# A change to a kernel

A Trainium2 kernel in Tile. Each change is traced through the code before it is run; then its result is given, and at the end why.

## The inputs

The reference program's inputs, by name, type and shape:

~~~text
x: float32 [8, 256, 256]
ctx_1024: float32 [8, 77, 256]
fside_BxS2_0: float32 [8, 77]
mask_BxS2_bk0: bool [8, 77]
g_xattn: float32 [4]
g_ffn: float32 [4]
L0_xattn_Wq: float32 [256, 256]
L0_xattn_bq: float32 [256]
L0_xattn_Wk: float32 [256, 256]
L0_xattn_bk: float32 [256]
L0_xattn_Wv: float32 [256, 256]
L0_xattn_bv: float32 [256]
L0_ffn_gate_w: float32 [8, 256]
L0_ffn_gate_bias: float32 [8]
L0_ffn_w1: float32 [8, 256, 256]
L0_ffn_w3: float32 [8, 256, 256]
L0_ffn_w2: float32 [8, 256, 256]
L0_ffn_sw1: float32 [512, 256]
L0_ffn_sw3: float32 [512, 256]
L0_ffn_sw2: float32 [256, 512]
L1_xattn_Wq: float32 [256, 256]
L1_xattn_Wk: float32 [256, 256]
L1_xattn_Wv: float32 [256, 256]
L1_xattn_Wo: float32 [256, 256]
L1_ffn_centroids: float32 [8, 256]
L1_ffn_ln_g: float32 [8, 256]
L1_ffn_ln_b: float32 [8, 256]
L1_ffn_w1: float32 [8, 256, 1024]
L1_ffn_b1: float32 [8, 1024]
L1_ffn_w2: float32 [8, 1024, 256]
L1_ffn_b2: float32 [8, 256]
L2_xattn_ln_x_g: float32 [256]
L2_xattn_ln_x_b: float32 [256]
L2_xattn_ln_l_g: float32 [256]
L2_xattn_ln_l_b: float32 [256]
L2_xattn_q_gamma: float32 [64]
L2_xattn_k_gamma: float32 [64]
L2_xattn_W_q: float32 [256, 256]
L2_xattn_W_kv: float32 [256, 512]
L2_xattn_W_out: float32 [256, 256]
L2_xattn_b_out: float32 [256]
L2_ffn_Ws1: float32 [256, 128]
L2_ffn_Ws2: float32 [128, 256]
L2_ffn_W1: float32 [8, 256, 128]
L2_ffn_W2: float32 [8, 128, 256]
L2_ffn_Wr: float32 [256, 8]
L3_xattn_Wq: float32 [256, 256]
L3_xattn_bq: float32 [256]
L3_xattn_Wkv: float32 [256, 512]
L3_xattn_bkv: float32 [512]
L3_xattn_Wp: float32 [256, 256]
L3_xattn_bp: float32 [256]
L3_ffn_Wg: float32 [256, 8]
L3_ffn_bg: float32 [8]
L3_ffn_We: float32 [8, 256, 256]
L3_ffn_be: float32 [8, 256]
~~~

## The kernel

This version passes the check below. Parts that the changes do not touch are left out, as marked.

~~~python
from contextlib import ExitStack
import concourse.bass as bass
import concourse.tile as tile
from concourse import mybir
from concourse.masks import make_identity
from concourse._compat import with_exitstack
F32 = mybir.dt.float32
F32R = mybir.dt.float32r
BF16 = mybir.dt.bfloat16
I32 = mybir.dt.int32
AF = mybir.ActivationFunctionType
ALU = mybir.AluOpType
AX = mybir.AxisListType
P = 128
B, S, S2, D = 8, 256, 77, 256
NT = B * S // P
E = 8
# ... lines 18 to 22 left out
TILES1 = NT + E - 1
TILES2 = 2 * NT + E - 1
NB = 4
TB = NT // NB
# ... lines 27 to 37 left out
for _name, _w in (
    ("g", 8), ("L0_gbias", 8), ("L3_bg", 8), ("L0_bv", 256), ("L2_bout", 256), ("L2_qg", 64),
    ("L2_kg", 64), ("L3_bv", 256), ("L3_bp", 256), ("fill", NT), ("page", 2 * E * E),
# ... lines 41 to 45 left out
BUFS = {
    "fTh": 2, "fTl": 2, "fx": 1, "xn": 2, "xTh": 2, "xTl": 2, "qh": 2, "ql": 2, "kdh": 2, "kdl": 2, "sp": 2, "pT": 2,
    "a": 2, "b": 3, "w": 4, "wah": 1, "wal": 1, "R": 1, "o": 2, "oTh": 2, "oTl": 2,
    "kb": 2,
}
def skewed(works, every=1, extra=()):
    live = []
    extra = list(extra)
    works = iter(works)
    more = True
    turn = 0
    while more or live or extra:
        if more and turn % every == 0:
            new = next(works, None)
            if new is None:
                more = False
            else:
                new = new if isinstance(new, list) else [new]
                live[:0] = new[:1]
                live += new[1:]
        turn += 1
        for w in list(live):
            if next(w, "end") == "end":
                live.remove(w)
        for w in list(extra):
            if next(w, "end") == "end":
                extra.remove(w)
def once(ready, work):
    while not ready():
        yield
    yield from work
# ... lines 77 to 79 left out
def tile_gated_blocks(ctx: ExitStack, tc: tile.TileContext, a, out):
    nc = tc.nc
    const = ctx.enter_context(tc.tile_pool(name="const", bufs=1))
    act = ctx.enter_context(tc.tile_pool(name="act", bufs=1))
    small = ctx.enter_context(tc.tile_pool(name="small", bufs=4))
# ... lines 85 to 91 left out
    def T(tag, shape, name, dt=F32):
        return act.tile(shape, dt, tag=tag, bufs=BUFS[tag], name=name)
    x = [const.tile([P, D], F32, tag=f"x{t}", name=f"x{t}") for t in range(NT)]
# ... lines 95 to 165 left out
    def normalize(src, dst, n, name, np_=P, twice=None, by_act=False):
# ... lines 167 to 172 left out
        def scaled(mul, add, d, s):
# ... lines 174 to 180 left out
            for j in range(n):
                if by_act:
                    nc.scalar.activation(
                        d(j), src(j), AF.Identity, bias=nb[:np_, j : j + 1],
# ... lines 185 to 273 left out
        py = one_bank(f"py_{name}_{t}")
        mm3(py[:, :D], list(zip(chunks((oh, ol), 0, P), chunks(w, 768, 1024))))
        add_scaled(t, py[:, :D], gate)
    def attention0(extra):
# ... lines 278 to 292 left out
        done = set()
        def work(b, got):
            qT = got["q"]
            ps = one_bank(f"s_L0_{b}")
            psv = ps[:, : 2 * S2].rearrange("p (j k) -> p j k", k=S2)
            for j in range(2):
                for c in range(2):
                    nc.tensor.matmul(
                        psv[:, j, :],
                        qT[:, c, j * P : (j + 1) * P],
                        kT[:, c, b * S2 : (b + 1) * S2],
                        start=(c == 0),
                        stop=(c == 1),
                    )
            m = small.tile([P, 16, 1], F32, tag="m", name=f"m_L0_{b}")
            first = nc.vector.tensor_reduce(m[:, :2, :], psv, AX.X, ALU.max).ins
            if not cleared:
                clear(first)
            sp = T("sp", [P, 2, S2], f"sp_L0_{b}")
            nc.vector.tensor_tensor(sp, psv, m[:, :2, :].to_broadcast([P, 2, S2]), ALU.subtract)
            yield
            pt = one_bank(f"spt_L0_{b}")
            for j in range(2):
                nc.tensor.transpose(pt[:S2, j * P : (j + 1) * P], sp[:, j, :], ident)
            pT = T("pT", [S2, 2 * P], f"pT_L0_{b}")
            nc.scalar.activation(pT, pt[:S2, : 2 * P], AF.Exp)
            yield
            for j in range(2):
                t = 2 * b + j
                av = one_bank(f"av_L0_{t}")
                nc.tensor.matmul(
                    av[:, : D + 1], pT[:, j * P : (j + 1) * P], v[:, b, :], start=True, stop=True
                )
                rec = small.tile([P, 1], F32, tag="rec0", name=f"rec_L0_{t}")
                nc.vector.reciprocal(rec, av[:, D : D + 1])
                nc.vector.tensor_scalar(rec, rec, gate, None, ALU.mult)
                add_scaled(t, av[:, :D], rec)
                done.add(t)
                yield
        def prepare(b, got):
            xn = norm_seq(b, "A0")
            yield
            xT = two_parts(transposed(xn, f"A0_{b}"), f"A0_{b}")
            yield
            qT = got["q"] = T("a", [P, 2, 256], f"qT_L0_{b}")
            pq = one_bank(f"pq_L0_{b}").rearrange("p (c q) -> p c q", c=2)
            for c in range(2):
                mm3(pq[:, c, :], list(zip(chunks(w, c * P, (c + 1) * P), chunks(xT, 0, 256))))
                nc.vector.tensor_scalar(qT[:, c, :], pq[:, c, :], col("L0_bq", c), None, ALU.add)
        def works():
            got = [{} for _ in range(B)]
            for n in range(B + 2):
                yield ([work(n - 2, got[n - 2])] if n > 1 else []) + (
                    [prepare(n, got[n])] if n < B else []
                )
        skewed(works(), 2, extra(done))
    def key_biases():
        src = T("b", [2, B * S2], "fside")
        nc.sync.dma_start(out=src, in_=a["fside"].partition_broadcast(2))
        kb = T("b", [2, B * S2], "kb", F32R)
        part = T("b", [2, B * S2], "fside_hi")
        nc.vector.tensor_copy(kb, src)
        nc.vector.tensor_scalar(part, f32(kb), ident[:2, 0:1], None, ALU.mult)
        nc.vector.tensor_tensor(src, src, f32(kb), ALU.subtract)
        nc.vector.scalar_tensor_tensor(kb, src, ident[:2, 1:2], part, ALU.mult, ALU.add)
        both = const.tile([2, P], F32R, tag="both", name="both")
        nc.vector.tensor_copy(both, ones[:2])
        return both, kb
    def attention16(layer, gate, kbias, vbias, qbias, key_bias, out_bias):
        L = f"L{layer}"
# ... lines 363 to 375 left out
        def put_keys(c, cs, pk):
# ... lines 377 to 380 left out
            else:
                nc.scalar.activation(h, pk, AF.Identity, bias=col(kbias, c))
# ... lines 383 to 417 left out
        done = set()
# ... lines 419 to 430 left out
        def work(t, got):
            q, kd = got["q"], got["kd"]
# ... lines 433 to 437 left out
            for c in range(2):
                for h in range(2):
# ... lines 440 to 447 left out
                    if key_bias is not None:
                        nc.tensor.matmul(ps, key_bias[0], got["kb"], start=False, stop=True)
# ... lines 450 to 476 left out
            for c in range(2):
                nc.tensor.matmul(
                    av[:, 136 * c : 136 * (c + 1)],
                    pT[: 8 * K1, 8 + c, :],
                    vr[: 8 * K1, b, 8 * c : 8 * c + 8, :].rearrange("p h d -> p (h d)"),
                    start=True, stop=True,
                )
                for g in range(4 * c, 4 * c + 4):
                    nc.tensor.matmul(
                        av[:, 34 * g : 34 * (g + 1)], pT[:, g, :], vp[:, b, g, :],
                        start=False, stop=True, skip_group_check=True,
                    )
                if c == 0:
# ... lines 490 to 496 stand in the diff
                    nc.gpsimd.tensor_tensor(x[t], x[t], out_bias, ALU.add)
            got["kd"] = block_keys(b)
            if key_bias is not None:
                kb = got["kb"] = T("kb", [2, 4 * S2], f"kb_{L}_{b}", F32R)
                nc.gpsimd.tensor_copy(
                    kb.rearrange("p (h k) -> p h k", k=S2),
                    f32(key_bias[1][:, b * S2 : (b + 1) * S2]).unsqueeze(1)
                    .to_broadcast([2, 4, S2]),
                )
            yield
            xT = two_parts(transposed(xn, f"A{layer}_{b}"), f"A{layer}_{b}")
            yield
            q = got["q"] = (
                T("qh", [P, 2, 256], f"qh_{L}_{b}", F32R),
                T("ql", [P, 2, 256], f"ql_{L}_{b}", F32R),
            )
            pq = one_bank(f"pq_{L}_{b}").rearrange("p (c q) -> p c q", c=2)
            for c in range(2):
                mm3(pq[:, c, :], list(zip(chunks(w, c * P, (c + 1) * P), chunks(xT, 0, 256))))
            if qbias is None:
                nc.scalar.copy(q[0], pq)
                lower(q[1], pq, q[0])
            else:
                for c in range(2):
                    nc.scalar.activation(
                        q[0][:, c, :], pq[:, c, :], AF.Identity, bias=qbias[:, c : c + 1]
                    )
                    nc.vector.scalar_tensor_tensor(
# ... lines 525 to 538 stand in the diff
            nc.gpsimd.tensor_tensor(
                ss[:np_, i : i + 16], ss[:np_, i : i + 16], half_down[:np_, :], ALU.pow
            )
    def attention2():
        w = attn_weights(2)
        gate = th[:, 2:3]
        bout = row("L2_bout")
        nc.vector.tensor_scalar(bout, bout, gate, None, ALU.mult)
        gam = const.tile([P, 1, 64], F32, tag="gam", name="gam")
        nc.vector.tensor_tensor(gam[:, 0, :], row("L2_qg"), row("L2_kg"), ALU.mult)
        nc.vector.tensor_scalar(gam, gam, 0.125, None, ALU.mult)
        R = T("R", [P, 6144], "R_L2")
# ... lines 551 to 561 left out
        for c in range(2):
            for n in range(2):
# ... lines 564 to 570 left out
                nc.scalar.activation(
                    cxT[:, c, n * half : (n + 1) * half], pt[:, :half],
                    AF.Identity, bias=col("L2_xb", c), scale=col("L2_xg", c),
# ... lines 574 to 586 left out
            sq = T("pT", [P, 256], f"sq_cx_{b}")
            nc.scalar.activation(sq[:S2], pk[:S2, :D], AF.Square)
            nc.vector.tensor_reduce(
                ssc[:S2, 4 * b : 4 * b + 4], sq[:S2].rearrange("p (h d) -> p h d", d=64),
                AX.X, ALU.add,
            )
        rms_scales(ssc, S2, 32)
        kcv = kc.rearrange("p b (h d) -> p (b h) d", d=64)
        nc.vector.tensor_tensor(
            kcv, kcv, ssc[:S2, :].unsqueeze(2).to_broadcast([S2, 32, 64]), ALU.mult
        )
        nc.vector.tensor_tensor(kcv, kcv, gam[:S2].to_broadcast([S2, 32, 64]), ALU.mult)
# ... lines 599 to 605 stand in the diff
                by_act=True,
            )
            for t in (2 * b, 2 * b + 1):
                nc.gpsimd.tensor_tensor(x[t], x[t], bout, ALU.add)
            yield
            pt = transposed(xn, f"A2_{b}")
            lnT = T("xn", [P, 2, 256], f"lnT_{b}")
            for c in range(2):
                nc.scalar.activation(
                    lnT[:, c, :], pt[:, c, :], AF.Identity,
                    bias=col("L2_lb", c), scale=col("L2_lg", c),
                )
# ... lines 618 to 624 left out
            nc.gpsimd.memset(vl[:, :, :, 64:65], 1.0)
            ss = small.tile([P, 2, 8], F32, tag="ssq", name=f"ss_{b}")
            for j in range(2):
                pq = one_bank(f"pq_L2_{b}_{j}")
                pv = one_bank(f"pv_L2_{b}_{j}")
                lj = chunks((lh, ll), j * P, (j + 1) * P)
                mm3(pq, list(zip(lj, chunks(w, 0, 512))))
                nc.scalar.copy(qk[:, j, :], pq)
                mm3(pv[:, :D], list(zip(lj, chunks(w, 512, 768))))
                nc.scalar.copy(vl[:, j, :, :64], pv[:, :D].rearrange("p (h d) -> p h d", d=64))
                sq = T("ql", [P, 512], f"sq_{b}_{j}")
                nc.gpsimd.tensor_tensor(sq, qk[:, j, :], qk[:, j, :], ALU.mult)
# ... lines 637 to 643 stand in the diff
                qk.rearrange("p j (h d) -> p (j h) d", d=64),
                qk.rearrange("p j (h d) -> p (j h) d", d=64),
                ss.rearrange("p j h -> p (j h)").unsqueeze(2).to_broadcast([P, 16, 64]), ALU.mult,
            )
            k = qk[:, :, D:].rearrange("p j (h d) -> p j h d", d=64)
            nc.gpsimd.tensor_tensor(
                k, k, gam.unsqueeze(1).to_broadcast([P, 2, 4, 64]), ALU.mult
            )
            qs = T("b", [P, 2, 4, P], f"qs_{b}", F32R)
            kh = T("a", [P, 2, 4, P], f"kh_{b}", F32R)
            kl = T("kdl", [P, 2, 256], f"kl_{b}", F32R)
            qv = qk[:, :, :D].rearrange("p j (g i d) -> p j g i d", i=2, d=64)
# ... lines 656 to 670 left out
            kb = kcz[:, b, :].rearrange("p (h d) -> p h d", d=64)
            for i in range(2):
                nc.scalar.copy(ckh[:, :, 64 * i : 64 * i + 64], kb)
            nc.vector.tensor_tensor(
                ckl.rearrange("p (h d) -> p h d", d=64), kb, f32(ckh[:, :, :64]), ALU.subtract
# ... lines 676 to 701 left out
            got["a"] = qT, kth, ktl, vl
        def work(t, got):
            qT, kth, ktl, vl = got["a"]
# ... lines 705 to 738 left out
            av = one_bank(f"av_L2_{t}")
            for h in range(4):
                for ck, (k0, kn) in enumerate(parts):
                    nc.tensor.matmul(
                        av[:, h * 65 : (h + 1) * 65],
                        pT[:kn, ck, h, :],
                        vc[:, b, h, :] if ck == 2 else vl[:, ck, h, :],
                        start=(ck == 0),
                        stop=(ck == 2),
                    )
                if h == 1:
# ... lines 750 to 769 stand in the diff
        bufs = {"route": 14, "gate": 2 * NB, "route1": 10}[tag]
        return small.tile([P, nt, n], F32, tag=tag, bufs=bufs, name=name)
    def route_logits(dst, xT, layer, name):
        pg = one_bank(f"pg_{name}")[:, : 2 * E].rearrange("p (t e) -> p t e", e=E)
        for j in range(2):
            for dc in range(2):
                nc.tensor.matmul(
                    pg[:, j, :], xT[:, dc, j * P : (j + 1) * P], gatew[:, layer, dc, :],
                    start=(dc == 0), stop=(dc == 1),
                )
        if layer < 3:
            nc.vector.tensor_copy(dst, pg)
# ... lines 782 to 787 left out
    def first_best(s, name):
# ... lines 789 to 791 left out
        hot = rt(f"hot_{name}", nt=nt)
        nc.vector.tensor_tensor(hot, s, over(best), ALU.is_equal)
        nc.vector.tensor_tensor(hot, hot, desc.to_broadcast([P, nt, E]), ALU.mult)
        place = rt(f"place_{name}", 1, nt)
        nc.vector.tensor_reduce(place, hot, AX.X, ALU.max)
        nc.vector.tensor_tensor(hot, hot, over(place), ALU.is_equal)
        return best, hot
# ... lines 799 to 816 left out
    class Slots:
        def __init__(self, ntiles, name):
            self.n, self.name = ntiles, name
            self.hb = small.tile([P, NT, E], BF16, tag="hb", bufs=1, name=f"hb_{name}")
# ... lines 821 to 824 left out
            self.new = small.tile([P, NB, E], F32, tag="new", bufs=1, name=f"new_{name}")
            self.edge = small.tile([P, NB, E], F32, tag="edge", bufs=1, name=f"edge_{name}")
        def block(self, k, hots):
            name = f"{self.name}_{k}"
            hb = self.hb
            mine = hb[:, k * TB : (k + 1) * TB, :]
# ... lines 831 to 835 left out
            rank = pr[:, : TB * E].rearrange("p (t e) -> p t e", e=E)
            total = pr[:, 256 : 256 + E]
            for j in range(TB):
                t = k * TB + j
# ... lines 840 to 844 left out
            for i in range((k + 1) * TB):
                nc.tensor.matmul(
                    total, ones, hb[:, i, :], start=(i == 0), stop=(i == (k + 1) * TB - 1)
                )
            full = small.tile([P, E, NT], F32, tag="full", bufs=1, name=f"full_{name}")
            nc.vector.tensor_tensor(
                full, total.unsqueeze(2).to_broadcast([P, E, NT]),
                row("fill").unsqueeze(1).to_broadcast([P, E, NT]), ALU.is_gt,
            )
            nc.vector.tensor_reduce(self.has[:, k + 1, :].unsqueeze(2), full, AX.X, ALU.add)
            before, after = self.has[:, k, :], self.has[:, k + 1, :]
            old, new, edge = self.old[:, k, :], self.new[:, k, :], self.edge[:, k, :]
# ... lines 857 to 862 left out
            nc.vector.tensor_reduce(new.unsqueeze(2), prod, AX.X, ALU.add)
            nc.vector.tensor_scalar(edge, before, float(P), None, ALU.mult)
            gain = small.tile([P, 1, E], F32, tag="gain", bufs=1, name=f"gain_{name}")
            nc.vector.tensor_tensor(gain[:, 0, :], new, old, ALU.subtract)
            at = rt(f"at_{name}", nt=TB)
            nc.vector.tensor_tensor(
                at, rank, edge.unsqueeze(1).to_broadcast([P, TB, E]), ALU.is_ge
            )
            nc.vector.tensor_tensor(at, at, gain.to_broadcast([P, TB, E]), ALU.mult)
            nc.vector.tensor_tensor(at, at, old.unsqueeze(1).to_broadcast([P, TB, E]), ALU.add)
            nc.vector.tensor_tensor(at, at, rank, ALU.add)
            pos = []
            for c, hot in enumerate(hots):
                mine = rt(f"mine_{name}_{c}", nt=TB)
                nc.vector.tensor_tensor(mine, at, hot, ALU.mult)
                pf = rt(f"pos_{name}_{c}", 1, nt=TB)
                nc.vector.tensor_reduce(pf, mine, AX.X, ALU.add)
                pi = small.tile([P, TB], I32, tag="pos", bufs=2 * NB, name=f"posi_{name}_{c}")
                nc.vector.tensor_copy(pi, pf.rearrange("p t o -> p (t o)"))
                pos.append(pi)
            more = small.tile([P, E], F32, tag="more", bufs=1, name=f"more_{name}")
            nc.vector.tensor_tensor(more, after, before, ALU.is_gt)
            nc.vector.tensor_tensor(more, more, gain[:, 0, :], ALU.mult)
            nc.vector.tensor_tensor(self.old[:, k + 1, :], more, old, ALU.add)
            return pos
        def experts(self):
            n = self.n
            nc.vector.tensor_tensor(self.new[:1], self.new[:1], self.edge[:1], ALU.add)
            begun = T("sp", [1, TILES2, NB * E], f"begun_{self.name}")
            nc.vector.tensor_tensor(
                begun[:, :n, :],
                self.new[:1].rearrange("p k e -> p (k e)").unsqueeze(1)
# ... lines 895 to 909 left out
            eid = small.tile([1, TILES2], I32, tag="eid", bufs=1, name=f"eid_{self.name}")
            nc.vector.tensor_scalar(
                eid[:, :n], wrap[:, :n, :].rearrange("p t o -> p (t o)"), 1.0, None, ALU.subtract
            )
            return eid
    class Places:
# ... lines 916 to 919 left out
        def scatter(self, k, pos, xns):
            for pi in pos:
                for j in range(TB):
# ... lines 923 to 930 left out
                    if self.scatters:
                        tc.declare_no_dep(ins, group=f"scatter_{self.name}", reason="places differ")
                    tc.add_to_no_dep_group(f"scatter_{self.name}", ins)
                    after(ins, cleared[0], "the places are cleared first")
                    self.scatters.append(ins)
        def tiles(self, i, n):
            xt = T("a", [P, 4, D], f"xt_{self.name}_{i}")
            ins = nc.sync.dma_start(
                out=xt[:, :n, :],
                in_=self.xs[i * P : (i + n) * P, :].rearrange("(n p) d -> p n d", p=P),
            ).ins
            for sc in self.scatters:
                after(ins, sc, "every token may lie in any tile")
            return xt
        def put(self, i, n, yt):
            nc.scalar.dma_start(
# ... lines 947 to 958 stand in the diff
                        in_=self.ys[:],
                        in_offset=bass.IndirectOffsetOnAxis(ap=pi[:, t % TB : t % TB + 1], axis=0),
                        bounds_check=self.n * P - 1,
# ... lines 962 to 968 stand in the diff
                        n = min(4, self.n - i)
                        xt = self.tiles(i, n)
                        yt = T("sp", [P, 4, D], f"yt_{self.name}_{i}")
                    e = nc.sync.value_load(eid[0:1, i : i + 1], min_val=0, max_val=E - 1)
                    w = [
                        weights(src[bass.ds(e, 1), :, :].rearrange("o p f -> p (o f)"),
                                f"w{k}_{self.name}_{i}")
                        for k, src in enumerate(srcs)
# ... lines 977 to 983 stand in the diff
            for c in range(2):
                nc.tensor.transpose(pt[:, c * P : (c + 1) * P], xt[:, c * P : (c + 1) * P], ident)
            yield
            yield from work(name, pt[:, :D].rearrange("p (c q) -> p c q", c=2), w, e, yt[:, j, :])
            if j == n - 1:
                self.put(i0, n, yt)
    def plain_tokens(pt, name):
        xT = T("oTh", [P, 2, P], f"xsT_{name}")
        nc.scalar.copy(xT, pt)
        return xT
    def plain_features(pt, name):
        xT = T("fx", [P, 2, 256], f"xT_{name}")
# ... lines 996 to 1005 left out
    def when_done(done, k):
        return lambda: all(t in done for t in range(k * TB, (k + 1) * TB))
    def gates_of(hots, scores, scale, name):
        gates = []
        for c, hot in enumerate(hots):
            g = rt(f"gate_{name}_{c}", 1, nt=TB)
            prod = rt(f"gates_{name}_{c}", nt=TB)
            nc.vector.tensor_tensor(prod, hot, scores, ALU.mult)
            nc.vector.tensor_reduce(g, prod, AX.X, ALU.add)
            nc.vector.tensor_scalar(g, g, scale, None, ALU.mult)
            gates.append(g)
        return gates
    def routes(route, done, first=()):
        def each():
            yield from first
            for k in range(NB):
                yield from once(when_done(done, k), route(k))
        return [each()]
    def shareds(shared, got):
        for b in range(B):
            yield from once(lambda: "x" in got[b], shared(b))
    def experts0():
# ... lines 1028 to 1038 left out
        w1, w3, w2 = part(0, 1024, 2), part(1024, 2048, 2), part(2048, 3072, 4)
        places = Places(TILES2, "F0")
        slots = Slots(TILES2, "F0")
        pos, gates = [], []
        got = [{} for _ in range(B)]
        normed = ("kdh", "kdh", "qh", "qh", "ql", "ql", "o", "o")
        def route(k):
            xns = []
            logits = rt(f"logits0_{k}", nt=TB)
            for b in (2 * k, 2 * k + 1):
# ... lines 1049 to 1053 left out
                got[b]["x"] = two_parts(pt, f"F0_{b}", ("fTh", "fTl"))
# ... lines 1055 to 1058 left out
            picked = rt(f"picked0_{k}", nt=TB)
            nc.vector.tensor_tensor(
                picked, scores, row("L0_gbias").unsqueeze(1).to_broadcast([P, TB, E]), ALU.add
# ... lines 1062 to 1065 left out
            pos.append(slots.block(k, hots))
            places.scatter(k, pos[k], xns)
            gates.append(gates_of(hots, scores, tg, f"F0_{k}"))
            yield
        def shared(b):
            name = f"F0s_{b}"
            xp = got[b]["x"]
# ... lines 1073 to 1075 left out
            for f in range(4):
                pu = one_bank(f"pu_{name}_{f}").rearrange("p (i q) -> p i q", i=2)
                for i, wi in enumerate((w1, w3)):
# ... lines 1079 to 1086 left out
            for j in range(2):
                py = one_bank(f"py_{name}_{j}")
                mm3(
                    py[:, :D],
                    [
                        (
                            tuple(p[:, f, j * P : (j + 1) * P] for p in (hh, hl)),
                            tuple(p[:, f, :] for p in w2),
                        )
                        for f in range(4)
                    ],
                )
                add_scaled(2 * b + j, py[:, :D], tg)
                yield
        def extra(done):
# ... lines 1102 to 1110 stand in the diff
            w13 = w[:, :1024].rearrange("p (i c f) -> p i c f", i=2, c=2)
            w2 = w[:, 1024:1536].rearrange("p (f d) -> p f d", d=D)
            pu = one_bank(f"pu_{name}")
            puv = pu.rearrange("p (i f q) -> p i f q", i=2, f=2)
            for i in range(2):
                for f in range(2):
                    for dc in range(2):
                        nc.tensor.matmul(
                            puv[:, i, f, :], w13[:, i, dc, f * P : (f + 1) * P], xT[:, dc, :],
                            start=(dc == 0), stop=(dc == 1),
                        )
            h = T("oTl", [P, 2, P], f"h_{name}")
            nc.scalar.activation(h, puv[:, 0], AF.Silu)
            nc.vector.tensor_tensor(h, h, puv[:, 1], ALU.mult)
            yield
            py = one_bank(f"py_{name}")
            for f in range(2):
                nc.tensor.matmul(
                    py[:, :D], h[:, f, :], w2[:, f, :], start=(f == 0), stop=(f == 1)
# ... lines 1130 to 1141 stand in the diff
            pb = one_bank(f"pb_{name}_{j}")
            nc.tensor.matmul(
                pb[:, :D], gT[:, j * P : (j + 1) * P], bias, start=True, stop=True
            )
            nc.vector.tensor_tensor(x[t], pb[:, :D], x[t], ALU.add)
    def experts1():
        tg = th[:, 5:6]
        places = Places(TILES1, "F1")
        slots = Slots(TILES1, "F1")
        pos, gates = [], []
        normed = []
        def route(k):
# ... lines 1154 to 1156 left out
            logits = rt(f"logits1_{k}", nt=TB)
            for b in (2 * k, 2 * k + 1):
# ... lines 1159 to 1161 left out
                normalize(
                    lambda j: x[2 * b + j], lambda j: xf[:, j, :], 2, f"F1_{b}",
# ... lines 1164 to 1166 left out
                for j in range(2):
                    add_scaled(2 * b + j, xf[:, j, :], tg)
                xT = plain_features(transposed(xf, f"F1_{b}"), f"F1_{b}")
                i = 2 * (b % 2)
                route_logits(logits[:, i : i + 2, :], xT, 1, f"F1_{b}")
                yield
            best, hot = first_best(logits, f"F1_{k}")
            pos.append(slots.block(k, (hot,)))
            places.scatter(k, pos[k], xns)
            gate = rt(f"gate_F1_{k}", 1, nt=TB)
            nc.scalar.activation(gate, best, AF.Sigmoid)
            nc.vector.tensor_scalar(gate, gate, tg, None, ALU.mult)
# ... lines 1179 to 1192 stand in the diff
            w2 = wd[:, :2048].rearrange("p (f d) -> p f d", d=D)
            xT = T("oTh", [P, 2, P], f"xsT_{name}")
            for c in range(2):
                nc.vector.tensor_scalar(
                    xT[:, c, :], pt[:, c, :], w[:, 2056 + c : 2057 + c], w[:, 2058 + c : 2059 + c],
                    ALU.mult, ALU.add,
                )
            h = T("pT", [P, 8, P], f"h_{name}")
            for f in range(8):
                if f % 4 == 0:
                    pu = one_bank(f"pu_{name}_{f}")
                q = pu[:, (f % 4) * P : (f % 4 + 1) * P]
                for dc in range(2):
                    nc.tensor.matmul(
                        q, w1[:, dc, f * P : (f + 1) * P], xT[:, dc, :],
                        start=(dc == 0), stop=(dc == 1),
                    )
                nc.scalar.activation(h[:, f, :], q, AF.Relu, bias=w[:, 2048 + f : 2049 + f])
            yield
            py = one_bank(f"py_{name}")
            for f in range(8):
                nc.tensor.matmul(
                    py[:, :D], h[:, f, :], w2[:, f, :], start=(f == 0), stop=(f == 7)
                )
            nc.vector.tensor_copy(y, py[:, :D])
        return extra, run
    def experts2():
# ... lines 1220 to 1230 left out
        places = Places(TILES1, "F2")
        slots = Slots(TILES1, "F2")
        pos, gates = [], []
        got = [{} for _ in range(B)]
# ... lines 1235 to 1238 left out
        def route(k):
# ... lines 1240 to 1242 left out
            logits = rt(f"logits2_{k}", nt=TB)
            for b in (2 * k, 2 * k + 1):
# ... lines 1245 to 1250 left out
                got[b]["x"] = two_parts(pt, f"F2_{b}", ("fTh", "fTl"))
# ... lines 1252 to 1255 left out
            pos.append(slots.block(k, (hot1,)))
            places.scatter(k, pos[k], xns)
            ratio = rt(f"ratio2_{k}", 1, nt=TB)
            nc.vector.tensor_tensor(ratio, best2, best1, ALU.subtract)
            nc.scalar.activation(ratio, ratio, AF.Exp)
            p1 = rt(f"p1_2_{k}", 1, nt=TB)
            nc.vector.tensor_scalar(p1, ratio, 1.0, None, ALU.add)
            nc.vector.reciprocal(p1, p1)
            gate = rt(f"gate_F2_{k}", 1, nt=TB)
            nc.vector.tensor_scalar(gate, p1, 1.0, tg, ALU.is_ge, ALU.mult)
            gates.append([gate])
            yield
        def shared(b):
            name = f"F2s_{b}"
            xp = got[b]["x"]
# ... lines 1271 to 1279 left out
            h = T("kb", [P, 256], f"h_{name}")
# ... lines 1281 to 1287 left out
                py = one_bank(f"py_{name}_{j}")
                mm3(
                    py[:, :D],
                    [
                        (
                            tuple(p[:, j * P : (j + 1) * P] for p in (hh, hl)),
                            (wsh[:, 256:], wsl[:, 256:]),
                        )
                    ],
                )
                add_scaled(2 * b + j, py[:, :D], tg)
        def extra(done):
# ... lines 1300 to 1308 stand in the diff
            pu = one_bank(f"pu_{name}")
            for dc in range(2):
                nc.tensor.matmul(
                    pu[:, :P], w[:, dc * P : (dc + 1) * P], xT[:, dc, :],
                    start=(dc == 0), stop=(dc == 1),
                )
            h = T("oTl", [P, P], f"h_{name}")
            square_relu(h, pu[:, :P])
            yield
            py = one_bank(f"py_{name}")
            nc.tensor.matmul(py[:, :D], h, w[:, 256:512], start=True, stop=True)
            nc.vector.tensor_copy(y, py[:, :D])
        return extra, run
    def experts3():
# ... lines 1323 to 1334 left out
        def work(b):
            name = f"F3_{b}"
            xn = norm_seq(b, "F3", "a")
            yield
            pt = transposed(xn, name)
            xT = plain_features(pt, name)
            xp = two_parts(pt, name, ("fTh", "fTl"))
            logits = rt(f"logits_{name}", nt=2)
            route_logits(logits, xT, 3, name)
            yield
            p = softmax8(logits, name)
            _, hot1, _, hot2 = two_best(p, name)
            gates = rt(f"gates_{name}", nt=2)
            nc.vector.tensor_tensor(hot1, hot1, hot2, ALU.add)
            nc.vector.tensor_tensor(gates, hot1, p, ALU.mult)
            z = rt(f"z_{name}", 1, nt=2)
            nc.vector.tensor_reduce(z, gates, AX.X, ALU.add)
            nc.vector.reciprocal(z, z)
# ... lines 1353 to 1362 stand in the diff
                        [
                            (l, tuple(p[:, e * D : (e + 2) * D] for p in w3[dc]))
                            for dc, l in enumerate(chunks(xp, j * P, (j + 1) * P))
                        ],
                    )
                    for i in range(2):
                        add_scaled(t, py[:, i * D : (i + 1) * D], gates[:, j, e + i : e + i + 1])
                nc.sync.dma_start(out=x_out[t], in_=x[t])
                yield
        def extra(done):
            def pipeline():
# ... lines 1374 to 1384 stand in the diff
                            live.remove(w)
                    yield
            return [pipeline()]
        return extra
    for t in range(2, NT):
        nc.scalar.dma_start(out=x[t], in_=x_in[t])
    gatew = const.tile([P, 4, 2, E], F32, tag="gatew", name="gatew")
    nc.scalar.dma_start(out=gatew, in_=a["gatew"])
    ebias = const.tile([E, D], F32, tag="ebias", name="ebias")
    nc.scalar.dma_start(out=ebias, in_=a["ebias"])
    b2 = const.tile([E, D], F32, tag="b2", name="b2")
    nc.scalar.dma_start(out=b2, in_=a["b2"])
# ... lines 1397 to 1400 left out
    def clear(first):
        zeros = T("kb", [P, D], "zeros")
# ... lines 1403 to 1409 left out
        after(cleared[0], first, "not before the weights and the context")
# ... lines 1411 to 1417 left out
    extra, run = experts0()
    attention0(extra)
    attend = run(lambda: attention16(1, th[:, 1:2], None, None, None, key_biases(), None))
    extra, run = experts1()
    attend(extra)
    attend = run(attention2)
    extra, run = experts2()
    attend(extra)
    attend = run(layer3)
    attend(experts3())
def _layout(i):
# ... lines 1429 to 1468 left out
    a["ebias"] = i["L3_ffn_be"]
    a["w0"] = np.stack(
# ... lines 1471 to 1476 left out
    a["w1"] = np.stack(
# ... lines 1478 to 1488 left out
    a["w1d"] = np.stack([flat(i["L1_ffn_w2"][e]) for e in range(E)])
    a["b2"] = i["L1_ffn_b2"]
    a["w2"] = np.stack([flat(i["L2_ffn_W1"][e], i["L2_ffn_W2"][e]) for e in range(E)])
# ... lines 1492 to 1504 left out
    rows = {
# ... lines 1506 to 1514 left out
        "fill": np.arange(NT, dtype=np.float32) * P,
# ... lines 1516 to 1524 left out
def kernel(**inputs):
# ... lines 1526 to 1528 left out
    from concourse import mybir as _mybir
    from concourse.bass_utils import run_bass_kernel_spmd as _run
# ... lines 1531 to 1543 left out
~~~

## The check

Each version is built for the chip and then run in the instruction-level simulator with its race detector on. The run must end, and the outputs must be finite and agree with the reference within bounds. A version can fail by a data race, a semaphore race, a deadlock, NaN or inf, wrong values, a read of memory that it has not written, or a refusal by the build. The simulator fills memory that was never written with NaN and refuses most reads of bytes that still belong to an earlier tile. Tile gives a tile its slot at its first write; tiles of one tag take their slots in the order in which the code first writes them, while other ready work may be reordered; a deadlock over slots is found when the kernel is built.

## Change 1, to the kernel above

~~~diff
--- before.py
+++ after.py
@@ -490,7 +490,9 @@
                     yield
             yield from normed_out(t, av, 16, w, gate, L)
             done.add(t)
-        def prepare(b, got):
+        def prepare(b, got, fetch):
+            fetch(b)
+            yield
             xn = norm_seq(b, f"A{layer}", by_act=True)
             if out_bias is not None:
                 for t in (2 * b, 2 * b + 1):
@@ -525,14 +527,16 @@
                         q[1][:, c, :], pq[:, c, :], qbias[:, c : c + 1], f32(q[0][:, c, :]),
                         ALU.add, ALU.subtract,
                     )
-        def works():
+        def works(fetch):
             got = [{} for _ in range(B)]
-            yield [prepare(0, got[0])]
+            yield [prepare(0, got[0], fetch)]
             yield []
             for b in range(B):
-                yield [work(2 * b, got[b])] + [prepare(b + 1, g) for g in got[b + 1 : b + 2]]
+                yield [work(2 * b, got[b])] + [
+                    prepare(b + 1, g, fetch) for g in got[b + 1 : b + 2]
+                ]
                 yield [work(2 * b + 1, got[b])]
-        return lambda extra: skewed(works(), 2, extra(done))
+        return lambda fetch, extra: skewed(works(fetch), 2, extra(done))
     def rms_scales(ss, np_, n):
         nc.gpsimd.tensor_scalar(ss[:np_, :n], ss[:np_, :n], 1.0 / 64.0, 1e-16, ALU.mult, ALU.max)
         for i in range(0, n, 16):
@@ -599,7 +603,9 @@
         nk = S + S2
         done = set()
         away = []
-        def prepare(b, got):
+        def prepare(b, got, fetch):
+            fetch(b)
+            yield
             xn = T("xn", [P, 2, D], f"xn_A2_{b}")
             normalize(
                 lambda j: x[2 * b + j], None, 2, f"A2_{b}", twice=lambda j: xn[:, j, :],
@@ -637,7 +643,8 @@
                 nc.vector.tensor_reduce(
                     ss[:, j, :], sq.rearrange("p (h d) -> p h d", d=64), AX.X, ALU.add
                 )
-                yield
+                if j == 0:
+                    yield
             rms_scales(ss.rearrange("p j h -> p (j h)"), P, 16)
             yield
             nc.vector.tensor_tensor(
@@ -750,20 +757,20 @@
                     yield
             yield from normed_out(t, av, 4, w, gate, "L2")
             done.add(t)
-        def works():
+        def works(fetch):
             got = [{} for _ in range(B)]
             for n in range(B + 2):
-                new = [prepare(n, got[n])] if n < B else []
+                new = [prepare(n, got[n], fetch)] if n < B else []
                 yield ([work(2 * n - 4, got[n - 2])] if n > 1 else []) + new
                 yield [work(2 * n - 3, got[n - 2])] if n > 1 else []
-        def run(extra):
+        def run(fetch, extra):
             kept = T("sp", [P, B, S2], "kept", mybir.dt.uint8)
             nc.sync.dma_start(
                 out=kept.rearrange("p b k -> p (b k)"), in_=a["mask"].partition_broadcast(P)
             )
             away.append(T("w", [P, B, S2], "away"))
             nc.vector.tensor_scalar(away[0], kept, 1.0, -NEG, ALU.subtract, ALU.mult)
-            skewed(works(), 2, extra(done))
+            skewed(works(fetch), 2, extra(done))
         return run
     def rt(name, n=E, nt=TB, bufs=None):
         tag = "route" if n == E else "gate" if name.startswith("gate") else "route1"
@@ -947,12 +954,13 @@
                 out=self.ys[i * P : (i + n) * P, :].rearrange("(n p) d -> p n d", p=P),
                 in_=yt[:, :n, :],
             )
-        def gather(self, pos, gates):
-            for t in range(NT):
-                if t % 2 == 0:
-                    yg = T("w", [P, 2060], f"yg_{self.name}_{t}")
+        def gather(self, b, pos, gates, tag):
+            n = len(pos[0])
+            yg = T(tag, [P, 2 * n * D], f"yg_{self.name}_{b}")
+            for j in range(2):
+                t = 2 * b + j
                 for k, pi in enumerate(pos[t // TB]):
-                    y = yg[:, (2 * (t % 2) + k) * D :][:, :D]
+                    y = yg[:, (n * j + k) * D :][:, :D]
                     nc.gpsimd.indirect_dma_start(
                         out=y,
                         out_offset=None,
@@ -962,7 +970,7 @@
                         oob_is_err=False,
                     )
                     add_scaled(t, y, gates[t // TB][k][:, t % TB, :])
-        def run(self, pos, eid, gates, srcs, work):
+        def run(self, pos, eid, gates, srcs, work, tag="w"):
             def works():
                 for i in range(self.n):
                     if i % 4 == 0:
@@ -977,7 +985,7 @@
                     ]
                     yield self.one(work, i, xt[:, i % 4, :], w, e, yt, i % 4, n, i - i % 4)
             skewed(works())
-            self.gather(pos, gates)
+            return lambda b: self.gather(b, pos, gates, tag)
         def one(self, work, i, xt, w, e, yt, j, n, i0):
             name = f"{self.name}_{i}"
             pt = one_bank(f"pt_{name}")
@@ -1102,9 +1110,9 @@
             return routes(route, done, shared_weights()) + [shareds(shared, got)]
         def run(before):
             eid = slots.experts()
-            later = before()
-            places.run(pos, eid, gates, [a["w0"]], work)
-            return later
+            attend = before()
+            fetch = places.run(pos, eid, gates, [a["w0"]], work)
+            return lambda extra: attend(fetch, extra)
         def work(name, pt, w, e, y):
             xT = plain_tokens(pt, name)
             w = w[0]
@@ -1130,12 +1138,12 @@
                 )
             nc.vector.tensor_copy(y, py[:, :D])
         return extra, run
-    def add_biases(ts, gates, bias, name):
+    def add_biases(ts, gates, bias, tag, name):
         n = len(ts)
         pg = one_bank(f"pgt_{name}")
         for j in range(n):
             nc.tensor.transpose(pg[:E, j * P : (j + 1) * P], gates[:, j, :], ident)
-        gT = T("fx", [E, n * P], f"gT_{name}")
+        gT = T(tag, [E, n * P], f"gT_{name}")
         nc.scalar.copy(gT, pg[:E, : n * P])
         yield
         for j, t in enumerate(ts):
@@ -1179,14 +1187,14 @@
             gates.append([gate])
             yield
             nc.vector.tensor_tensor(hot, hot, over(gate), ALU.mult)
-            yield from add_biases(range(k * TB, (k + 1) * TB), hot, b2, f"F1_{k}")
+            yield from add_biases(range(k * TB, (k + 1) * TB), hot, b2, "fx", f"F1_{k}")
         def extra(done):
             return routes(route, done)
         def run(before):
             eid = slots.experts()
-            later = before()
-            places.run(pos, eid, gates, [a["w1"], a["w1d"]], work)
-            return later
+            attend = before()
+            fetch = places.run(pos, eid, gates, [a["w1"], a["w1d"]], work)
+            return lambda extra: attend(fetch, extra)
         def work(name, pt, w, e, y):
             w, wd = w
             w1 = w[:, :2048].rearrange("p (c f) -> p c f", c=2)
@@ -1300,9 +1308,9 @@
             return routes(route, done, shared_weights()) + [shareds(shared, got)]
         def run(before):
             eid = slots.experts()
-            later = before()
-            places.run(pos, eid, gates, [a["w2"]], work)
-            return later
+            attend = before()
+            fetch = places.run(pos, eid, gates, [a["w2"]], work, "a")
+            return lambda extra: attend(fetch, extra)
         def work(name, pt, w, e, y):
             xT = plain_tokens(pt, name)
             w = w[0]
@@ -1353,10 +1361,12 @@
             nc.vector.tensor_scalar(z, z, tg, None, ALU.mult)
             nc.vector.tensor_tensor(gates, gates, over(z), ALU.mult)
             yield
-            yield from add_biases((2 * b, 2 * b + 1), gates, ebias, name)
+            yield from add_biases((2 * b, 2 * b + 1), gates, ebias, "kb", name)
             for j in range(2):
                 t = 2 * b + j
                 for e in range(0, E, 2):
+                    if e == 4:
+                        yield
                     py = one_bank(f"py_{name}_{j}_{e}")
                     mm3(
                         py,
@@ -1374,11 +1384,12 @@
                 for c in range(2):
                     yield from split_weights(c)
                 live = []
-                b = turn = 0
+                b, turn = 0, 4
                 while b < B or live:
-                    if b < B and turn % 2 == 0 and {2 * b, 2 * b + 1} <= done:
+                    if b < B and turn >= 4 and {2 * b, 2 * b + 1} <= done:
                         live.append(work(b))
                         b += 1
+                        turn = 0
                     turn += 1
                     for w in list(live):
                         if next(w, "end") == "end":
~~~

### Trace

1. Hunks in diff order.
- `attention16.prepare`: new argument `fetch`; `fetch(b)` and a `yield` go in front of `norm_seq`.
- `works(fetch)` passes it on; the returned lambda takes `fetch, extra`.
- `attention2.prepare`: the same two lines; the `yield` after `j == 1` goes.
- `attention2.run(fetch, extra)`: tags `sp` (`kept`) and `w` (`away`) as before.
- `gather(b, pos, gates, tag)`: one sequence per call, tile `[P, 2*n*D]` of tag `w` or `a`, indices into `pos` and `gates`.
- `Places.run`: returns a lambda instead of gathering.
- The three `run(before)`: return `lambda extra: attend(fetch, extra)`.
- `add_biases`: new `tag`; `fx` for F1, `kb` for F3.
- `experts3`: a yield at `e == 4`, and a start every 4 turns in place of 2.

2. Names and arity. `attend = before()` gets either the lambda of `attention16` or `run` of `attention2`; both take `(fetch, extra)`. The caller's `attend(extra)` and `attend(experts3())` give one argument to the new lambda. `layer3` is left out; every change here agrees with it returning what `attention16` returns. `gather` holds no `yield`, so `fetch(b)` executes when called rather than making an unused generator. Both `add_biases` calls pass five arguments in order. This closes.

3. Does every token get its expert output once? `attention16.works` makes `prepare(0)`, then `got[b + 1 : b + 2]` for b = 0..6 gives `prepare(1)` to `prepare(7)`; b = 7 gives an empty slice. `attention2.works` makes n = 0..7. For b = 0, t = 0, 1; for b = 3, t = 6, 7 with `pos[1]` and columns 2, 3; for b = 7, t = 14, 15 with `pos[3]` and columns 2, 3. All 16 tiles once.

4. The gather tile. F0 has n = 2: 1024 columns, offsets (2j+k)·256 = 0, 256, 512, 768. F1 and F2 have n = 1: 512 columns, offsets 0, 256. Every `y` lies inside, is written by the indirect DMA and then read by `add_scaled`. The old 2060-column tile shrinks; `xt` of tag `a` already has 1024 columns, so no tag grows there.

5. Is `ys` complete when read? `skewed(works())` in `Places.run` ends before the lambda is returned, so every `put` stands earlier in the code than every gather. `put` goes out on the scalar queue and the gather on GpSimd; the Trainium skill (DMA: Bandwidth & Descriptors) says two DMAs are ordered only by a completion wait. That wait comes from Tile's tracking of `self.ys`, whose declaration is left out; the access pair `put` then `self.ys[:]` is the old one, with its code order kept. The only printed `declare_no_dep` is for scatters. A later layer's scatter writes `self.xs`, while the gather reads `self.ys`. No printed line removes an order.

6. Could `x[t]` be normalized before its fetch? In `prepare`, `fetch(b)` emits the adds on `x[2b]` and `x[2b+1]` in one step, and `norm_seq` comes a step later. Attention adds its output to `x[t]` in `work`, later still; where there is an output bias, `prepare` adds it after the normalize in code. Shared-expert adds ran in the extras of the previous `skewed`, which returns only when `extra` is empty. The order is the dataflow order.

7. Does the additional yield make `work` start before `got["q"]` exists? In `attention16`, prepare now has four steps: fetch; norm, `kd`, `kb`; `xT`; `q`. Works are taken every second turn. `prepare(0)` runs at turns 0, 1, 2, 3 and sets `q` in turn 3. `work(0)` is taken at turn 4. `prepare(1)` is taken at turn 4 too and runs 4, 5, 6, 7; `work(2)` is taken at turn 8. The last, `prepare(7)`, is taken at 28 and ends at 31; `work(14)` comes at 32. It fits with no turn to spare, and holds for each b.

8. For `attention2`, one yield is added in front and one removed at j = 1, so `got["a"]` is set in the same turn as before. `prepare(n)` is taken at turn 4n, `work(2n)` at 4n+8. The j = 1 body moves into the step of `rms_scales`, whose reads of `ss` follow the reduces in code. Earlier tiles (`xn`, `lnT`, `qk`, `vl`) are written a turn later, so their overlap with older works only shortens.

9. Do `pos` and `gates` survive now that the next layer's routes run beside the gathers? Tag `pos` has 2·NB = 8 buffers; F0 fills 8. F1's `block(0)` needs one of them. It runs only after `when_done(done, 0)`, t = 0..3 done, and by then `fetch(0)` and `fetch(1)` are emitted, so the k = 0 pair is free after DMAs that do not depend on F1. For k = 1 the second of that pair serves; k = 2 and 3 need k = 1's pair, read by `fetch(2)` and `fetch(3)`, also emitted. Tag `gate` has 8 too, and the same count holds. F2 finds F0's remaining four. No cycle.

10. Can tag `w` (4) starve? For layer 2, `away` holds one to the end of attention. F1's `work` needs two `w` tiles at once (`w, wd`) after `before()` has already run, so set-up can hold at most two. Two plus `away`, counting no other use, leaves at least one for `yg`, released by its `add_scaled` within the same step. In layer 1, F0's own weights needed at least one beside any set-up, so, counting no other use, `yg` has one. Other uses inside the left-out lines cannot be seen.

11. Why `a` for F2? F3's `w3[dc]` holds high and low parts of E·D = 2048 columns for two dc: four 2048-column tiles, which suits the four slots of `w`; held through all of F3, they would deadlock a `yg` of tag `w` after them. The change passes `"a"`. F2's `xt` ran through `a` (2) after `layer3` set up. In F3, `norm_seq(b, "F3", "a")` holds one slot from step 1 to the transposes in step 2; `yg` is read out in its own step. The readers of `xn` are transposes that do not wait for a later `yg`. No cycle in the printed lines.

12. F3 timing. Steps: norm; transposes and `xp`; gates; `gT`; biases and j = 0, e = 0, 2; e = 4, 6; j = 1, e = 0, 2; e = 4, 6. Eight steps, a start every four turns: `turn` is set to 0, becomes 1, and reaches 4 after four iterations. So two works live. `fTh` has 2: `xp(b+2)` is written at step 10 of work b, after b's last read at step 8. `gates` lives from step 3 to 8; the next work's step 3 is turn 7, with 14 route buffers for two works. `py` is consumed before each new yield, so no bank is held across it.

13. `gT` in `kb`: `[8, 256]`, 1024 bytes per partition, under the existing `[2, 308]` F32R tile's 1232. It is written by ScalarE from PSUM and read by TensorE: legal. Two slots, lifetime two steps, one new per four turns. Whether layer 3 passes a key bias is left out; with one, two `kb` tiles could be live across works, and `gT` would wait for a release that attention provides on its own.

14. Weighing. No fault is found. The riskiest new access is the gather inside the attention pipeline, sharing `w`, `a`, `pos` and `gate` with later layers; `when_done` and the release within `fetch` close it, and `skewed(works())` in `Places.run` puts all of `ys` before it. The remaining risk is a slot deadlock through left-out users of `w`, `a` or `kb`. The forecast is a pass.

Verdict before the run: it passes the check (chance of passing: 80 in 100).

### Result

The version passed the check.

## Why change 1 passed

A near version deadlocked:

~~~text
DeadlockException: Deadlock detected!
Tile yg_F2_1_12196 (needed by I-12199, InstDMACopy from kernel.py::963) is waiting for a slot of tag 'w' of pool 'act' (bufs=4); all of that tag's slots are held by w3h_0_12110, w3h_1_12151, w3l_0_12111, w3l_1_12152.
Tile kdh_L3_3_12618 (needed by I-12619, InstTensorTensor from kernel.py::423) is waiting for a slot of tag 'kdh' of pool 'act' (bufs=2); all of that tag's slots are held by kdh_L3_1_12237, kdh_L3_2_12405.
Tile kdl_L3_3_12620 (needed by I-12621, InstTensorTensor from kernel.py::423) is waiting for a slot of tag 'kdl' of pool 'act' (bufs=2); all of that tag's slots are held by kdl_L3_1_12239, kdl_L3_2_12407.
[cut]
~~~

From that version to this one (the hunks that bear on the fault; 4 others are left out):

~~~diff
--- before.py
+++ after.py
@@ -955,10 +955,11 @@
                 in_=yt[:, :n, :],
             )
-        def gather(self, b, pos, gates):
-            yg = T("w", [P, 2060], f"yg_{self.name}_{b}")
+        def gather(self, b, pos, gates, tag):
+            n = len(pos[0])
+            yg = T(tag, [P, 2 * n * D], f"yg_{self.name}_{b}")
             for j in range(2):
                 t = 2 * b + j
                 for k, pi in enumerate(pos[t // TB]):
-                    y = yg[:, (2 * j + k) * D :][:, :D]
+                    y = yg[:, (n * j + k) * D :][:, :D]
                     nc.gpsimd.indirect_dma_start(
                         out=y,
@@ -970,5 +971,5 @@
                     )
                     add_scaled(t, y, gates[t // TB][k][:, t % TB, :])
-        def run(self, pos, eid, gates, srcs, work):
+        def run(self, pos, eid, gates, srcs, work, tag="w"):
             def works():
                 for i in range(self.n):
@@ -985,5 +986,5 @@
                     yield self.one(work, i, xt[:, i % 4, :], w, e, yt, i % 4, n, i - i % 4)
             skewed(works())
-            return lambda b: self.gather(b, pos, gates)
+            return lambda b: self.gather(b, pos, gates, tag)
         def one(self, work, i, xt, w, e, yt, j, n, i0):
             name = f"{self.name}_{i}"
@@ -1309,5 +1310,5 @@
             eid = slots.experts()
             attend = before()
-            fetch = places.run(pos, eid, gates, [a["w2"]], work)
+            fetch = places.run(pos, eid, gates, [a["w2"]], work, "a")
             return lambda extra: attend(fetch, extra)
         def work(name, pt, w, e, y):
~~~

The riskiest place is the last attention layer, where F2's gathers now run beside F3's set-up. Tag `w` has four slots. `split_weights` fills them with four tiles that stay until the last F3 work has read them.

F3's `work(b)` starts only when `{2 * b, 2 * b + 1} <= done`. Those tiles must pass through attention, and attention on sequence b reads `x[t]` only after `fetch(b)` has added the expert output. A later `yg` of tag `w` therefore waits for F3, while F3 waits for that `yg`.

The near version shows this cycle: `yg_F2_1_12196` waits for `w`, all held by `w3h_0_12110`, `w3h_1_12151`, `w3l_0_12111` and `w3l_1_12152`. The `kdh` and `kdl` waits are likely consequences: sequences 1 and 2 hold both slots while stalled behind the fetch.

What keeps this version right is `work, "a")` in `experts2`, carried through `tag` to `yg = T(tag, [P, 2 * n * D], ...)`. With n = 1 that is 512 columns, under the 1024 of `xt` in the same tag. The `a` tile F3 itself uses is read out before its work needs a later fetch.

The deciding rule, a tile waiting until a slot of its tag is released, comes from the message. Four other hunks between the near version and this one are left out; whether any of them is needed as well is not run.

On a chip. No chip run of this version is shown, and a pass in the simulator leaves that open.

The trace in hindsight. The forecast was right. Step 11 decided it: it named the four long-lived `w3` tiles against four `w` slots and the deadlock of a `yg` of tag `w`, which the near run shows. Recounted: `prepare(7)` is taken at turn 28 and `work(14)` at 32; F3 takes eight working steps with a start every four turns; `gT` takes 1024 bytes against 1232. Steps 2, 5, 10 and 13 leaned on left-out lines (`layer3`, the declaration of `ys`, the set-up's use of `w`, layer 3's key bias). The pass settles the slot doubts of steps 9 to 13 for the build, and the `ys` order for the simulator only.

To carry over. When a gather moves from before a layer into its pipeline, list the tiles of the gather's tag that live to the end of that layer. If they can fill every slot and their last readers need the gather's result, the gather can deadlock; giving it another tag, as here, is one cure.
